# First complete raw-Bass version of the two-layer block: group norm, quantised low-pass filter, query mask, value gain, second group norm and 3x3 convolution on five engines with hand-written semaphores

A Trainium2 kernel in raw Bass, reviewed for correctness before it was run.

## The reference

~~~python
import numpy as np
import jax
import jax.numpy as jnp
def _softmax(x, axis=-1):
    return jax.nn.softmax(x, axis=axis)
def _gelu(x):
    return jax.nn.gelu(x, approximate=True)
def _silu(x):
    return jax.nn.silu(x)
def _sigmoid(x):
    return jax.nn.sigmoid(x)
def _layernorm(x, axis=-1, eps=1e-5):
    m = jnp.mean(x, axis=axis, keepdims=True)
    v = jnp.var(x, axis=axis, keepdims=True)
    return (x - m) / jnp.sqrt(v + eps)
def _scatter_add(tgt, idx, src, axis=0):
    return tgt.at[idx].add(src)
def _segment_sum(src, seg, n):
    return jax.ops.segment_sum(src, seg, n)
kernel_name = 'mk_conv_preact_d2_conv_nchw256_140a3e'
def setup_inputs(seed: int = 0):
    np.random.seed(seed)
    _w = jnp.asarray
    def _rec_inputs():
        import jax
        import jax.numpy as jnp
        _gk = jax.random.key(seed)
        x = -0.0006537 + 1.001 * jax.random.normal(jax.random.fold_in(_gk, 1), (1, 256, 96, 96), jnp.float32)
        return x
    x = _rec_inputs()
    def _L0_conv_setup():
        import jax, jax.numpy as jnp
        import numpy as np
        CUTOFF = 0.05
        def _freq_filter(x_chw, filter_type):
            x = jax.lax.stop_gradient(x_chw)
            C, H, W = x.shape
            a = jnp.abs(x)
            mn = a.min(axis=(1, 2), keepdims=True)
            ptp = a.max(axis=(1, 2), keepdims=True) - mn
            q = jnp.floor(255.0 * (a - mn) / ptp)
            f = jnp.fft.fftshift(jnp.fft.fft2(q), axes=(-2, -1))
            crow, ccol = (H // 2, W // 2)
            dr, dc = (int(CUTOFF * crow), int(CUTOFF * ccol))
            m = jnp.zeros((H, W), dtype=q.dtype)
            m = m.at[crow - dr:crow + dr, ccol - dc:ccol + dc].set(1.0)
            if filter_type == 'low_pass':
                m = 1.0 - m
            out = jnp.abs(jnp.fft.ifft2(jnp.fft.ifftshift(f * m, axes=(-2, -1))))
            return out.astype(x_chw.dtype)
        def _conv1x1(x, w, b):
            return jnp.einsum('oc,bchw->bohw', w, x) + b[None, :, None, None]
        key = jax.random.key(seed)
        ks = jax.random.split(key, 7)
        B, C, H, W = (1, 256, 96, 96)
        fuse = jax.random.normal(ks[0], (B, C, H, W), dtype=jnp.float32)
        s = 1.0 / np.sqrt(C)
        Wq = jax.random.normal(ks[1], (C, C), dtype=jnp.float32) * s
        bq = jax.random.normal(ks[2], (C,), dtype=jnp.float32) * 0.01
        Wk = jax.random.normal(ks[3], (C, C), dtype=jnp.float32) * s
        bk = jax.random.normal(ks[4], (C,), dtype=jnp.float32) * 0.01
        Wv = jax.random.normal(ks[5], (C, C), dtype=jnp.float32) * s
        bv = jax.random.normal(ks[6], (C,), dtype=jnp.float32) * 0.01
        return {'fuse': fuse, 'Wq': Wq, 'bq': bq, 'Wk': Wk, 'bk': bk, 'Wv': Wv, 'bv': bv}
    _L0_conv_all = _L0_conv_setup()
    _L0_conv_in = {k: v for k, v in _L0_conv_all.items() if k in ('Wq', 'bq', 'Wk', 'bk', 'Wv', 'bv', )}
    del _L0_conv_all
    def _L1_conv_setup():
        import jax, jax.numpy as jnp
        import numpy as np
        KERNEL = (3, 3)
        PADDING = (1, 1)
        STRIDE = (1, 1)
        IN_CHANNELS = 256
        OUT_CHANNELS = 256
        key = jax.random.key(seed)
        k1, k2 = jax.random.split(key)
        x = jax.random.normal(k1, (32, IN_CHANNELS, 56, 56), dtype=jnp.float32)
        w = jax.random.normal(k2, (IN_CHANNELS * KERNEL[0] * KERNEL[1], OUT_CHANNELS), dtype=jnp.float32) * 0.02
        return {'x': x, 'weight_matrix': w}
    _L1_conv_all = _L1_conv_setup()
    _L1_conv_in = {k: v for k, v in _L1_conv_all.items() if k in ('weight_matrix', )}
    del _L1_conv_all
    return {
        "x": x,
        "L0_conv_Wq": _L0_conv_in["Wq"],
        "L0_conv_bq": _L0_conv_in["bq"],
        "L0_conv_Wk": _L0_conv_in["Wk"],
        "L0_conv_bk": _L0_conv_in["bk"],
        "L0_conv_Wv": _L0_conv_in["Wv"],
        "L0_conv_bv": _L0_conv_in["bv"],
        "L1_conv_weight_matrix": _L1_conv_in["weight_matrix"],
    }
def reference(x, L0_conv_Wq, L0_conv_bq, L0_conv_Wk, L0_conv_bk, L0_conv_Wv, L0_conv_bv, L1_conv_weight_matrix):
    import jax
    import jax.numpy as jnp
    def _L0_conv_ref(fuse, Wq, bq, Wk, bk, Wv, bv):
        import jax, jax.numpy as jnp
        import numpy as np
        CUTOFF = 0.05
        def _freq_filter(x_chw, filter_type):
            x = jax.lax.stop_gradient(x_chw)
            C, H, W = x.shape
            a = jnp.abs(x)
            mn = a.min(axis=(1, 2), keepdims=True)
            ptp = a.max(axis=(1, 2), keepdims=True) - mn
            q = jnp.floor(255.0 * (a - mn) / ptp)
            f = jnp.fft.fftshift(jnp.fft.fft2(q), axes=(-2, -1))
            crow, ccol = (H // 2, W // 2)
            dr, dc = (int(CUTOFF * crow), int(CUTOFF * ccol))
            m = jnp.zeros((H, W), dtype=q.dtype)
            m = m.at[crow - dr:crow + dr, ccol - dc:ccol + dc].set(1.0)
            if filter_type == 'low_pass':
                m = 1.0 - m
            out = jnp.abs(jnp.fft.ifft2(jnp.fft.ifftshift(f * m, axes=(-2, -1))))
            return out.astype(x_chw.dtype)
        def _conv1x1(x, w, b):
            return jnp.einsum('oc,bchw->bohw', w, x) + b[None, :, None, None]
        B, C, H, W = fuse.shape
        scale = 1.0 / C ** 0.5
        FQ = jnp.broadcast_to(_freq_filter(fuse[0], 'high_pass'), fuse.shape)
        FK = jnp.broadcast_to(_freq_filter(fuse[0], 'low_pass'), fuse.shape)
        fuse_Query = _conv1x1(FQ, Wq, bq).reshape(B, C, H * W)
        fuse_Q_mask = fuse_Query.reshape(B * H, C * W)
        fuse_Query_t = jnp.transpose(fuse_Query, (0, 2, 1))
        fuse_Key = _conv1x1(FK, Wk, bk).reshape(B, C, H * W)
        Fuse_Q_mask = jnp.max(fuse_Q_mask, axis=0, keepdims=True)
        mask_KQ = jnp.einsum('bnc,bcm->bnm', fuse_Query_t, fuse_Key) * scale
        mask_KQ = jax.nn.softmax(mask_KQ, axis=0)
        mask_KQ = jnp.max(mask_KQ, axis=1)
        mask_KQ = mask_KQ.reshape(-1, W)
        mask_KQ = jnp.max(mask_KQ, axis=-1, keepdims=True)
        mask = (mask_KQ @ Fuse_Q_mask).reshape(B, C, H, W)
        fuse_Value = _conv1x1(fuse, Wv, bv)
        return fuse_Value + fuse_Value * mask
    def _L1_conv_ref(x, weight_matrix):
        import jax, jax.numpy as jnp
        import numpy as np
        KERNEL = (3, 3)
        PADDING = (1, 1)
        STRIDE = (1, 1)
        IN_CHANNELS = 256
        OUT_CHANNELS = 256
        kh, kw = KERNEL
        c_in = IN_CHANNELS
        c_out = weight_matrix.shape[1]
        w = weight_matrix.reshape(c_in, kh, kw, c_out).transpose(3, 0, 1, 2)
        out = jax.lax.conv_general_dilated(x, w, window_strides=STRIDE, padding=[(PADDING[0], PADDING[0]), (PADDING[1], PADDING[1])], dimension_numbers=('NCHW', 'OIHW', 'NCHW'))
        return out
    def _gn(v, G=32, eps=1e-5):
        B_, C_, H_, W_ = v.shape
        g = v.reshape(B_, G, C_ // G, H_, W_)
        m = jnp.mean(g, axis=(2, 3, 4), keepdims=True)
        s = jnp.var(g, axis=(2, 3, 4), keepdims=True)
        return ((g - m) / jnp.sqrt(s + eps)).reshape(v.shape)
    def _ln_c(v, eps=1e-6):
        m = jnp.mean(v, axis=1, keepdims=True)
        s = jnp.var(v, axis=1, keepdims=True)
        return (v - m) / jnp.sqrt(s + eps)
    def _ln_t(v, eps=1e-5):
        m = jnp.mean(v, axis=-1, keepdims=True)
        s = jnp.var(v, axis=-1, keepdims=True)
        return (v - m) / jnp.sqrt(s + eps)
    def _to_tokens(v):
        B_, C_, H_, W_ = v.shape
        return v.reshape(B_, C_, H_ * W_).transpose(0, 2, 1)
    def _from_tokens(t, like):
        B_, C_, H_, W_ = like.shape
        return t.transpose(0, 2, 1).reshape(B_, C_, H_, W_)
    x = x + _L0_conv_ref(_gn(x), L0_conv_Wq, L0_conv_bq, L0_conv_Wk, L0_conv_bk, L0_conv_Wv, L0_conv_bv)
    x = x + _L1_conv_ref(_gn(x), L1_conv_weight_matrix)
    return x
_drawn_inputs = setup_inputs
def setup_inputs(seed=0):
    import zlib
    import numpy as np
    out = dict(_drawn_inputs(seed))
    spreads = {}
    factors = {'L0_conv_bq': 8.0, 'L0_conv_bv': 5.405, 'L1_conv_weight_matrix': 6.83}
    for name, (base, spread) in spreads.items():
        noise = np.random.default_rng([zlib.crc32(name.encode()), seed]).standard_normal(out[name].shape)
        drawn = base * np.exp(spread * noise) if base else spread * noise
        out[name] = jnp.asarray(drawn.astype(out[name].dtype))
    for name, factor in factors.items():
        out[name] = (out[name] * factor).astype(out[name].dtype)
    return out
~~~

## The kernel

A first version; none has passed the check yet.

The kernel computes both residual layers in one launch. The softmax over a batch axis of size one is replaced by the constant one, so the key branch disappears. The 4x4 kept frequencies become a 25-term real basis: integer levels are projected with three exact bf16 table parts, and the field is rebuilt with a split float32r product. Chunks of 512 pixels are pipelined over two-slot rings between ScalarE, VectorE, TensorE and GpSimd. SBUF regions are reused from one phase to the next, and each engine counts its own semaphores.

~~~python
from contextlib import ExitStack
import numpy as np
import concourse.bass as bass
from concourse import mybir
ALU = mybir.AluOpType
ACT = mybir.ActivationFunctionType
AX = mybir.AxisListType
F32 = mybir.dt.float32
F32R = mybir.dt.float32r
BF16 = mybir.dt.bfloat16
U16 = mybir.dt.uint16
P = 128
C, H, W = 256, 96, 96
HALVES = C // P
PIX = H * W
TILES = PIX // P
CHUNK = 512
CHUNKS = PIX // CHUNK
CT = CHUNK // P
PAIRS = CHUNKS // 2
GROUPS = 32
GC = C // GROUPS
MODS = 8
NB = 25
QCOLS = C * W // P
ROUND = 2.0 ** 23
LOADS = 6
LOADW = PIX // LOADS
EPS = 1e-5
SBLK = 32
SK = 3 * SBLK
HP, WP = H + 2, W + 2
CR = 4
CCH = H // CR
CW = CR * W
def frequency_tables():
    def f32r(a):
        b = a.astype(np.float32).view(np.uint32).astype(np.uint64)
        b = (b + 0x7FF + ((b >> 12) & 1)) & 0xFFFFF000
        return b.astype(np.uint32).view(np.float32)
    def bf16_bits(a):
        b = a.astype(np.float32).view(np.uint32).astype(np.uint64)
        return ((b + 0x7FFF + ((b >> 16) & 1)) >> 16).astype(np.uint16)
    def bf16_value(bits):
        return (bits.astype(np.uint32) << 16).view(np.float32).astype(np.float64)
    def basis(n):
        a = 2 * np.pi * np.arange(n) / n
        return np.stack([np.ones(n), np.cos(a), np.sin(a), np.cos(2 * a), np.sin(2 * a)])
    bh, bw = basis(H), basis(W)
    fwd = np.einsum("ih,jw->hwij", bh, bw).reshape(PIX, NB)
    table = np.zeros((PIX, 3, SBLK), np.uint16)
    rest = fwd
    for part in range(3):
        bits = bf16_bits(rest)
        table[:, part, :NB] = bits
        rest = rest - bf16_value(bits)
    forward = np.ascontiguousarray(table.reshape(TILES, P, SK).transpose(1, 0, 2))
    def even(b):
        return np.stack([b[0], 2 * b[1], 2 * b[2], b[3], b[4]])
    def odd(b):
        z = np.zeros_like(b[0])
        return np.stack([z, z, z, -b[4], b[3]])
    eh, ew, oh, ow = even(bh), even(bw), odd(bh), odd(bw)
    prod = lambda a, b: np.einsum("ih,jw->ijhw", a, b).reshape(NB, PIX) / PIX
    inverse = np.zeros((SK, CHUNKS, 2, CHUNK), np.float32)
    for part, g in enumerate((prod(eh, ew) - prod(oh, ow), prod(eh, ow) + prod(oh, ew))):
        hi = f32r(g)
        lo = f32r(g - hi)
        for block, v in enumerate((hi, lo, hi)):
            inverse[block * SBLK:block * SBLK + NB, :, part, :] = v.reshape(NB, CHUNKS, CHUNK)
    return forward, np.ascontiguousarray(inverse)
def small_constants():
    out = np.zeros((P, 2 * P + SK), np.float32)
    out[:, :P] = np.eye(P)
    out[:, P:2 * P] = np.kron(np.eye(P // GC), np.full((GC, GC), 1.0 / GC))
    for a in range(3):
        for b in range(3):
            for r in range(NB):
                out[a * SBLK + r, 2 * P + b * SBLK + r] = 1.0
    return out
def peeled(eng, count, body):
    body(0, True)
    with eng.Fori(1, count) as i:
        body(i, False)
def build(nc, x, wqT, bq, wvT, bv, wconv, forward, inverse, consts, out):
    ctx = ExitStack()
    with ctx:
        def sb(name, shape, dt=F32):
            return ctx.enter_context(nc.sbuf_tensor(name, shape, dt))
        def sem(name):
            return ctx.enter_context(nc.semaphore(name))
        region_a = sb("region_a", [P, HALVES * HP * WP])
        xn = region_a[:, 0:HALVES * PIX].rearrange("p (a n) -> p a n", a=HALVES)
        padded = region_a[:, :].rearrange("p (a h w) -> p a h w", a=HALVES, h=HP)
        value = sb("value", [P, HALVES, PIX])
        region_w = sb("region_w", [P, HALVES * 9 * C])
        wc = region_w[:, :].rearrange("p (a t o) -> p a t o", a=HALVES, t=9)
        fwd_words = TILES * SK // 2
        fwd_u16 = region_w[:, 0:fwd_words].bitcast(U16)
        fwd_sb = region_w[:, 0:fwd_words].bitcast(BF16)
        qmax = region_w[:, fwd_words:fwd_words + MODS * TILES]
        mask_px = region_w[:, fwd_words + MODS * TILES:fwd_words + 2 * MODS * TILES]
        scratch = sb("scratch", [P, 6144])
        absx = scratch[:, 0:1024].rearrange("p (u n) -> p u n", u=2)
        level = scratch[:, 1024:2048].rearrange("p (u n) -> p u n", u=2)
        nearest = scratch[:, 2048:2560].bitcast(BF16).rearrange("p (u n) -> p u n", u=2)
        above = scratch[:, 2560:3072].bitcast(BF16).rearrange("p (u n) -> p u n", u=2)
        qT = scratch[:, 3072:3584].bitcast(BF16).rearrange("p (u n) -> p u n", u=2)
        wv_sb = scratch[:, 5632:6144].rearrange("p (a o) -> p a o", a=HALVES)
        bq_rows = scratch[:, 3584:3840]
        bq_rest = scratch[:, 3840:4096]
        sums_sb = scratch[:, 4096:4352]
        table_ring = sb("table_ring", [SK, 2, 2, CHUNK], F32R)
        sq_re = scratch[:, 0:1024].rearrange("p (u n) -> p u n", u=2)
        sq_im = scratch[:, 1024:2048].rearrange("p (u n) -> p u n", u=2)
        fq = scratch[:, 2048:4096].rearrange("p (u a n) -> p u a n", u=2, a=HALVES)
        x_ring = scratch[:, 0:2048].rearrange("p (u a n) -> p u a n", u=2, a=HALVES)
        mask_rep = scratch[:, 2048:3072].rearrange("p (u t g k) -> p u t g k", u=2, t=CT, k=MODS)
        wq_sb = sb("wq_sb", [P, HALVES, C])
        cst = sb("cst", [P, 2 * P + SK])
        ident, group_mean, stacker = cst[:, 0:P], cst[:, P:2 * P], cst[0:SK, 2 * P:2 * P + SK]
        ident_b = sb("ident_b", [P, 2, P], BF16)
        ones_b = sb("ones_b", [SK, P], BF16)
        bq_parts = sb("bq_parts", [SK, C], BF16)
        bq_cast = sb("bq_cast", [SK, C], BF16)
        stacked = sb("stacked", [SK, C], F32R)
        bv_sb = sb("bv_sb", [P, HALVES])
        stats = sb("stats", [P, HALVES, CHUNKS, 6])
        mv = sb("mv", [P, HALVES, 2])
        gn_t = sb("gn_t", [P, 8, HALVES])
        rstd = sb("rstd", [P, 2, HALVES])
        nbias = sb("nbias", [P, 2, HALVES])
        ext = sb("ext", [P, 2, CHUNKS])
        qz = sb("qz", [P, 6, HALVES])
        banks = [ctx.enter_context(nc.psum_tensor(f"bank{i}", [P, CHUNK], F32)) for i in range(4)]
        quad = ctx.enter_context(nc.psum_tensor("quad", [P, 4, CHUNK], F32))
        qT_ps = banks[0:2]
        sums_ps = banks[2]
        small_ps = banks[3]
        v_ps = quad
        field_ps = banks
        query_ps = quad
        mask_ps = banks[0:2]
        conv_ps = quad
        s_x = [[sem(f"x_in{a}_{i}") for i in range(LOADS)] for a in range(HALVES)]
        s_cst, s_wv, s_bias, s_fwd, s_wq, s_wc = (sem(n) for n in (
            "cst_in", "wv_in", "bias_in", "fwd_in", "wq_in", "wconv_in"))
        s_table = [sem("table_in0"), sem("table_in1")]
        s_xr = [sem("x_again0"), sem("x_again1")]
        dve_step = sem("dve_step")
        s_prep = sem("prep_done")
        s_gps = sem("group_psum")
        s_gin = sem("group_in")
        s_var = sem("variance_ready")
        s_std = sem("std_ready")
        s_norm = sem("norm_ready")
        s_xn = sem("xn_ready")
        s_ext = sem("extrema_ready")
        s_qz = sem("level_scale_ready")
        s_abs, s_level, s_near, s_quant = (sem(n) for n in (
            "abs_ready", "level_ready", "nearest_ready", "quantised"))
        s_T, s_qT, s_dft = sem("transposed"), sem("qT_ready"), sem("sums_added")
        s_v, s_vout = sem("v_product"), sem("v_ready")
        s_ssb, s_stack_ps, s_stack = (sem(n) for n in ("sums_copied", "sums_stacked_psum", "sums_stacked"))
        s_field, s_sq, s_pow, s_fq = (sem(n) for n in (
            "field_ready", "squares_ready", "power_ready", "fq_ready"))
        s_query, s_qmax = sem("query_ready"), sem("query_reduced")
        s_mask, s_rep, s_mT = sem("mask_ready"), sem("mask_spread"), sem("mask_transposed")
        s_gain, s_x1, s_stat2 = sem("gained"), sem("x1_ready"), sem("x1_counted")
        s_pad, s_rows = sem("pad_zero"), sem("rows_normalised")
        s_conv, s_out_sb, s_stored = sem("conv_ready"), sem("out_ready"), sem("out_stored")
        block = ctx.enter_context(nc.Block())
        def chunk(i, u):
            return bass.ds((2 * i + u) * CHUNK, CHUNK)
        @block.sync
        def _(sp):
            for a in range(HALVES):
                for i in range(LOADS):
                    sp.dma_start(xn[:, a, i * LOADW:(i + 1) * LOADW],
                                 x[a * P:(a + 1) * P, i * LOADW:(i + 1) * LOADW]).then_inc(s_x[a][i], 16)
                if a == 0:
                    sp.dma_start(cst[:, :], consts).then_inc(s_cst, 16)
            sp.dma_start(fwd_u16, forward.rearrange("p t k -> p (t k)")).then_inc(s_fwd, 16)
            sp.dma_start(wv_sb, wvT.rearrange("(a p) o -> p a o", p=P)).then_inc(s_wv, 16)
            sp.dma_start(wq_sb[:, :, :], wqT.rearrange("(a p) o -> p a o", p=P)).then_inc(s_wq, 16)
            sp.dma_start(bv_sb[:, :], bv).then_inc(s_bias, 16)
            sp.wait_ge(s_prep, 3)
            for r in range(3):
                sp.dma_start(bq_rows[r * SBLK:r * SBLK + 1, :], bq.rearrange("(a n) -> a n", a=1)
                             ).then_inc(s_bias, 16)
            def x_again(i, first):
                for u in range(2):
                    if not first:
                        sp.wait_ge(s_x1, 4 * i + 2 * u - 2)
                    sp.dma_start(x_ring[:, u], x.rearrange("(a p) n -> p a n", p=P)[:, :, chunk(i, u)]
                                 ).then_inc(s_xr[u], 16)
            sp.wait_ge(s_fq, 2 * CHUNKS)
            peeled(sp, PAIRS, x_again)
            sp.wait_ge(s_rep, CHUNKS)
            sp.dma_start(wc.rearrange("p a t o -> p a (t o)"),
                         wconv.rearrange("(a p) n -> p a n", p=P)).then_inc(s_wc, 16)
            with sp.Fori(0, CCH) as i:
                sp.wait_ge(s_out_sb, 2 * i + 2)
                sp.dma_start(out.rearrange("(a p) n -> p a n", p=P)[:, :, bass.ds(i * CW, CW)],
                             value[:, :, bass.ds(i * CW, CW)]).then_inc(s_stored, 16)
            sp.wait_ge(s_stored, 16 * CCH)
        @block.gpsimd
        def _(pool):
            pool.memset(bq_rows[0:SK, :], 0.0).then_inc(s_prep, 1)
            pool.memset(ones_b[:, :], 1.0).then_inc(s_prep, 1)
            pool.memset(bq_parts[:, :], 0.0).then_inc(s_prep, 1)
            def table(i, first):
                for u in range(2):
                    if not first:
                        pool.wait_ge(s_field, 4 * i + 2 * u - 2)
                    pool.dma_start(table_ring[:, u], inverse[:, bass.ds(2 * i + u, 1)].rearrange(
                        "k o f n -> k (o f) n")).then_inc(s_table[u], 16)
            peeled(pool, PAIRS, table)
            with pool.Fori(0, PAIRS) as i:
                for u in range(2):
                    pool.wait_ge(s_xr[u], 16 * (i + 1))
                    for a in range(HALVES):
                        pool.wait_ge(s_gain, 4 * i + 2 * u + a + 1)
                        v = value[:, a, chunk(i, u)]
                        pool.tensor_tensor(v, v, x_ring[:, u, a], ALU.add).then_inc(s_x1, 1)
            pool.memset(padded[:, :, 0, :], 0.0).then_inc(s_pad, 1)
            pool.memset(padded[:, :, HP - 1, :], 0.0).then_inc(s_pad, 1)
            pool.memset(padded[:, :, 1:HP - 1, 0:1], 0.0).then_inc(s_pad, 1)
            pool.memset(padded[:, :, 1:HP - 1, WP - 1:WP], 0.0).then_inc(s_pad, 1)
        @block.scalar
        def _(act):
            def std(n, lo, hi):
                act.wait_ge(s_var, n)
                act.activation(gn_t[:, 4, lo:hi], gn_t[:, 3, lo:hi], ACT.Sqrt).then_inc(s_std, 1)
            def normalise(a):
                act.wait_ge(s_norm, a + 1)
                with act.Fori(0, LOADS) as c:
                    v = xn[:, a, bass.ds(c * LOADW, LOADW)]
                    act.activation(v, v, ACT.Identity, bias=nbias[:, 0, a:a + 1],
                                   scale=rstd[:, 0, a:a + 1]).then_inc(s_xn, 1)
            def levels(a, n, i, first):
                for u in range(2):
                    act.activation(absx[:, u], xn[:, a, chunk(i, u)], ACT.Abs).then_inc(s_abs, 1)
                for u in range(2):
                    act.wait_ge(s_abs, 2 * n + u + 1)
                    if not first:
                        act.wait_ge(s_quant, 2 * n + u - 1)
                    act.activation(level[:, u], absx[:, u], ACT.Relu, bias=qz[:, 4, a:a + 1],
                                   scale=qz[:, 3, a:a + 1]).then_inc(s_level, 1)
            def qT_copy(n, first):
                for u in range(2):
                    act.wait_ge(s_T, 2 * n + u + 1)
                    if not first:
                        act.wait_ge(s_dft, 2 * n + u - 1)
                    act.activation(qT[:, u], qT_ps[u][:, :], ACT.Copy).then_inc(s_qT, 1)
            def v_copy(i):
                for u in range(2):
                    act.wait_ge(s_v, 2 * i + u + 1)
                    for m in range(HALVES):
                        act.activation(value[:, m, chunk(i, u)], v_ps[:, 2 * u + m], ACT.Identity,
                                       bias=bv_sb[:, m:m + 1]).then_inc(s_vout, 1)
            std(1, 0, 1)
            normalise(0)
            std(2, 1, 2)
            normalise(1)
            act.wait_ge(s_qz, 1)
            levels(0, 0, 0, True)
            levels(0, 1, 1, False)
            qT_copy(0, True)
            with act.Fori(2, PAIRS) as i:
                levels(0, i, i, False)
                qT_copy(i - 1, False)
            qT_copy(PAIRS - 1, False)
            act.wait_ge(s_qz, 2)
            act.wait_ge(s_bias, 16 * 4)
            levels(1, PAIRS, 0, False)
            with act.Fori(1, PAIRS) as i:
                levels(1, i + PAIRS, i, False)
                v_copy(i - 1)
                qT_copy(i + (PAIRS - 1), False)
            v_copy(PAIRS - 1)
            qT_copy(2 * PAIRS - 1, False)
            def squares(n, a):
                act.wait_ge(s_field, n + 1)
                act.activation(sq_im[:, a], field_ps[2 * a + 1][:, :], ACT.Square).then_inc(s_sq, 1)
                act.activation(sq_re[:, a], field_ps[2 * a][:, :], ACT.Square).then_inc(s_sq, 1)
            def root(i, u, a, first):
                act.wait_ge(s_pow, 4 * i + 2 * u + a + 1)
                if not first:
                    act.wait_ge(s_query, 2 * i + u - 1)
                act.activation(fq[:, u, a], sq_re[:, a], ACT.Sqrt).then_inc(s_fq, 1)
            def moduli(i, first, last=False):
                for u in range(2):
                    for a in range(HALVES):
                        root(i, u, a, first)
                        if u == 0 or not last:
                            squares(4 * i + 2 * u + a + 2, a)
            squares(0, 0)
            squares(1, 1)
            moduli(0, True)
            with act.Fori(1, PAIRS - 1) as i:
                moduli(i, False)
            moduli(PAIRS - 1, False, True)
            def spread(i, first):
                for u in range(2):
                    if not first:
                        act.wait_ge(s_mT, 2 * i + u - 1)
                    src = mask_px[:, bass.ds((2 * i + u) * CT * MODS, CT * MODS)].rearrange(
                        "p (t g k) -> p t g k", t=CT, g=1).broadcast_to([P, CT, P // MODS, MODS])
                    act.activation(mask_rep[:, u], src, ACT.Copy).then_inc(s_rep, 1)
            act.wait_ge(s_mask, 1)
            peeled(act, PAIRS, spread)
            std(3, 0, 2)
            act.wait_ge(s_norm, 3)
            act.wait_ge(s_pad, 4)
            with act.Fori(0, CCH) as i:
                for a in range(HALVES):
                    act.activation(padded[:, a, bass.ds(i * CR + 1, CR), 1:W + 1],
                                   value[:, a, bass.ds(i * CW, CW)].rearrange("p (h w) -> p h w", w=W),
                                   ACT.Identity, bias=nbias[:, 1, a:a + 1],
                                   scale=rstd[:, 1, a:a + 1]).then_inc(s_rows, 1)
        @block.tensor
        def _(pe):
            def group_sums(n, lo, hi):
                pe.wait_ge(s_gin, 2 * n + 1)
                pe.matmul(small_ps[:, 8 * n:8 * n + hi - lo], group_mean, mv[:, lo:hi, 0],
                          start=True, stop=True).then_inc(s_gps, 1)
                pe.wait_ge(s_gin, 2 * n + 2)
                pe.matmul(small_ps[:, 8 * n + 4:8 * n + 4 + hi - lo], group_mean, gn_t[:, 2, lo:hi],
                          start=True, stop=True).then_inc(s_gps, 1)
            def transposes(n, first):
                for u in range(2):
                    pe.wait_ge(s_quant, 2 * n + u + 1)
                    if not first:
                        pe.wait_ge(s_qT, 2 * n + u - 1)
                    for t in range(CT):
                        o = qT_ps[u][:, t * P:(t + 1) * P]
                        pe.matmul(o, nearest[:, u, t * P:(t + 1) * P], ident_b[:, 0, :], start=True, stop=False)
                        last = pe.matmul(o, above[:, u, t * P:(t + 1) * P], ident_b[:, 1, :],
                                         start=False, stop=True)
                    last.then_inc(s_T, 1)
            def sums(a, n, i, start=False, stop=False):
                for u in range(2):
                    pe.wait_ge(s_qT, 2 * n + u + 1)
                    for t in range(CT):
                        last = pe.matmul(sums_ps[0:SK, a * P:(a + 1) * P],
                                         fwd_sb[:, bass.ds(((2 * i + u) * CT + t) * SK, SK)],
                                         qT[:, u, t * P:(t + 1) * P],
                                         start=start and u == 0 and t == 0,
                                         stop=stop and u == 1 and t == CT - 1)
                    last.then_inc(s_dft, 1)
            def v_product(i, first):
                for u in range(2):
                    for m in range(HALVES):
                        if not first:
                            pe.wait_ge(s_vout, 4 * i + 2 * u + m - 3)
                        for k in range(HALVES):
                            last = pe.matmul(v_ps[:, 2 * u + m], wv_sb[:, k, m * P:(m + 1) * P],
                                             xn[:, k, chunk(i, u)], start=k == 0, stop=k == HALVES - 1)
                    last.then_inc(s_v, 1)
            pe.wait_ge(s_cst, 16)
            group_sums(0, 0, 1)
            group_sums(1, 1, 2)
            pe.wait_ge(s_prep, 4)
            pe.wait_ge(s_fwd, 16)
            transposes(0, True)
            transposes(1, False)
            sums(0, 0, 0, start=True)
            with pe.Fori(2, PAIRS) as i:
                transposes(i, False)
                sums(0, i - 1, i - 1)
            sums(0, PAIRS - 1, PAIRS - 1, stop=True)
            pe.wait_ge(s_wv, 16)
            pe.wait_ge(s_xn, 2 * LOADS)
            v_product(0, True)
            transposes(PAIRS, False)
            v_product(1, False)
            transposes(PAIRS + 1, False)
            sums(1, PAIRS, 0, start=True)
            with pe.Fori(2, PAIRS) as i:
                v_product(i, False)
                transposes(i + PAIRS, False)
                sums(1, i + (PAIRS - 1), i - 1)
            sums(1, 2 * PAIRS - 1, PAIRS - 1, stop=True)
            pe.wait_ge(s_ssb, 1)
            pe.matmul(small_ps[0:SK, 0:C], stacker, sums_sb[0:SK, :], start=True, stop=True).then_inc(s_stack_ps, 1)
            def fields(i, u, first):
                pe.wait_ge(s_table[u], 16 * (i + 1))
                for a in range(HALVES):
                    if not first:
                        pe.wait_ge(s_sq, 8 * i + 4 * u + 2 * a - 2)
                    for part in range(2):
                        last = pe.matmul(field_ps[2 * a + part][:, :], stacked[:, a * P:(a + 1) * P],
                                         table_ring[:, u, part], start=True, stop=True)
                    last.then_inc(s_field, 1)
            def query(i, u, first):
                pe.wait_ge(s_fq, 4 * i + 2 * u + 2)
                if not first:
                    pe.wait_ge(s_qmax, 2 * i + u - 1)
                for t in range(CT):
                    o = query_ps[:, 2 * u + t // 2, (t % 2) * C:(t % 2 + 1) * C]
                    for a in range(HALVES):
                        pe.matmul(o, fq[:, u, a, t * P:(t + 1) * P], wq_sb[:, a, :], start=a == 0, stop=False)
                    last = pe.matmul(o, ones_b[:, :], bq_parts[:, :], start=False, stop=True)
                last.then_inc(s_query, 1)
            pe.wait_ge(s_stack, 1)
            pe.wait_ge(s_wq, 16)
            pe.wait_ge(s_vout, 2 * CHUNKS)
            fields(0, 0, True)
            fields(0, 1, False)
            query(0, 0, True)
            fields(1, 0, False)
            query(0, 1, True)
            with pe.Fori(1, PAIRS - 1) as i:
                fields(i, 1, False)
                query(i, 0, False)
                fields(i + 1, 0, False)
                query(i, 1, False)
            fields(PAIRS - 1, 1, False)
            query(PAIRS - 1, 0, False)
            query(PAIRS - 1, 1, False)
            def mask_transposes(i, first):
                for u in range(2):
                    pe.wait_ge(s_rep, 2 * i + u + 1)
                    if not first:
                        pe.wait_ge(s_gain, 4 * i + 2 * u - 2)
                    for t in range(CT):
                        last = pe.transpose(mask_ps[u][:, t * P:(t + 1) * P],
                                            mask_rep[:, u, t].rearrange("p g k -> p (g k)"), ident)
                    last.then_inc(s_mT, 1)
            peeled(pe, PAIRS, mask_transposes)
            group_sums(2, 0, 2)
            def conv(i, u, first, rows):
                pe.wait_ge(s_rows, rows)
                for m in range(HALVES):
                    if not first:
                        pe.wait_ge(s_out_sb, 4 * i + 2 * u + m - 3)
                    for k in range(HALVES):
                        for tap in range(9):
                            last = pe.matmul(conv_ps[:, 2 * u + m, 0:CW], wc[:, k, tap, m * P:(m + 1) * P],
                                             padded[:, k, bass.ds((2 * i + u) * CR + tap // 3, CR),
                                                    tap % 3:tap % 3 + W],
                                             start=k == 0 and tap == 0, stop=k == HALVES - 1 and tap == 8)
                    last.then_inc(s_conv, 1)
            pe.wait_ge(s_wc, 16)
            pe.wait_ge(s_pad, 4)
            conv(0, 0, True, 4)
            conv(0, 1, True, 6)
            with pe.Fori(1, CCH // 2 - 1) as i:
                conv(i, 0, False, 4 * i + 4)
                conv(i, 1, False, 4 * i + 6)
            conv(CCH // 2 - 1, 0, False, 2 * CCH)
            conv(CCH // 2 - 1, 1, False, 2 * CCH)
        @block.vector
        def _(dve):
            steps = [0]
            def step(ins):
                steps[0] += 1
                ins.then_inc(dve_step, 1)
                dve.wait_ge(dve_step, steps[0])
            def group_norm(layer, n, lo, hi):
                w = hi - lo
                row = [gn_t[:, j, lo:hi] for j in range(8)]
                for a in range(lo, hi):
                    ins = dve.bn_aggr(mv[:, a, :], stats[:, a].rearrange("p c s -> p (c s)"))
                ins.then_inc(s_gin, 1)
                dve.wait_ge(s_gin, 2 * n + 1)
                dve.wait_ge(s_gps, 2 * n + 1)
                mean = small_ps[:, 8 * n:8 * n + w]
                step(dve.tensor_tensor(row[0], mv[:, lo:hi, 0], mean, ALU.subtract))
                step(dve.tensor_copy(row[1], mean))
                step(dve.tensor_tensor(row[2], row[0], row[0], ALU.mult))
                dve.tensor_tensor(row[2], row[2], mv[:, lo:hi, 1], ALU.add).then_inc(s_gin, 1)
                dve.wait_ge(s_gps, 2 * n + 2)
                dve.tensor_scalar(row[3], small_ps[:, 8 * n + 4:8 * n + 4 + w], EPS, None, ALU.add
                                  ).then_inc(s_var, 1)
                dve.wait_ge(s_std, n + 1)
                dve.wait_ge(s_var, n + 1)
                step(dve.reciprocal(row[5], row[4]))
                step(dve.tensor_tensor(row[6], row[5], row[5], ALU.mult))
                step(dve.tensor_tensor(row[6], row[6], row[3], ALU.mult))
                step(dve.tensor_scalar(row[6], row[6], -0.5, 1.5, ALU.mult, ALU.add))
                step(dve.tensor_tensor(rstd[:, layer, lo:hi], row[5], row[6], ALU.mult))
                dve.scalar_tensor_tensor(nbias[:, layer, lo:hi], row[1], -1.0, rstd[:, layer, lo:hi],
                                         ALU.mult, ALU.mult).then_inc(s_norm, 1)
            def half_stats(a):
                for i in range(LOADS):
                    dve.wait_ge(s_x[a][i], 16)
                    for j in range(LOADW // CHUNK):
                        ins = dve.bn_stats(stats[:, a, i * (LOADW // CHUNK) + j],
                                           xn[:, a, i * LOADW + j * CHUNK:i * LOADW + (j + 1) * CHUNK])
                step(ins)
            def extrema(a):
                with dve.Fori(0, LOADS) as c:
                    dve.wait_ge(s_xn, c + (1 + a * LOADS))
                    for j, op in enumerate((ALU.max, ALU.min)):
                        dve.tensor_reduce(ext[:, j, bass.ds(c, 1)], xn[:, a, bass.ds(c * LOADW, LOADW)], AX.X, op,
                                          apply_absolute_value=True).then_inc(s_ext, 1)
                dve.wait_ge(s_ext, 2 * LOADS * (a + 1))
                z = [qz[:, j, a:a + 1] for j in range(6)]
                step(dve.tensor_reduce(z[0], ext[:, 0, 0:LOADS], AX.X, ALU.max))
                step(dve.tensor_reduce(z[1], ext[:, 1, 0:LOADS], AX.X, ALU.min))
                step(dve.tensor_tensor(z[2], z[0], z[1], ALU.subtract))
                step(dve.reciprocal(z[5], z[2]))
                step(dve.tensor_scalar(z[3], z[5], 255.0 * (1.0 + 2.0 ** -22), None, ALU.mult))
                dve.scalar_tensor_tensor(z[4], z[1], -1.0, z[3], ALU.mult, ALU.mult).then_inc(s_qz, 1)
            def quantise(n, first):
                for u in range(2):
                    dve.wait_ge(s_level, 2 * n + u + 1)
                    if not first:
                        dve.wait_ge(s_T, 2 * n + u - 1)
                    dve.tensor_scalar(nearest[:, u], level[:, u], ROUND, -ROUND, ALU.add, ALU.add
                                      ).then_inc(s_near, 1)
                for u in range(2):
                    dve.wait_ge(s_near, 2 * n + u + 1)
                    dve.tensor_tensor(above[:, u], level[:, u], nearest[:, u], ALU.is_lt).then_inc(s_quant, 1)
            half_stats(0)
            group_norm(0, 0, 0, 1)
            half_stats(1)
            group_norm(0, 1, 1, 2)
            for j, sign in enumerate((1.0, -1.0)):
                ins = dve.tensor_scalar(ident_b[:, j], ident, sign, None, ALU.mult)
            ins.then_inc(s_prep, 1)
            extrema(0)
            peeled(dve, PAIRS, quantise)
            extrema(1)
            with dve.Fori(PAIRS, 2 * PAIRS) as n:
                quantise(n, False)
            dve.wait_ge(s_bias, 16 * 4)
            for part in range(3):
                rows = slice(part * SBLK, part * SBLK + 1)
                src = bq_rows if part == 0 else bq_rest
                step(dve.tensor_copy(bq_cast[:, :], src[0:SK, :]))
                step(dve.tensor_copy(bq_parts[rows, :], bq_cast[rows, :]))
                if part < 2:
                    step(dve.tensor_tensor(bq_rest[0:SK, :], src[0:SK, :], bq_cast[:, :], ALU.subtract))
            dve.wait_ge(s_dft, 4 * PAIRS)
            dve.tensor_copy(sums_sb[0:SK, :], sums_ps[0:SK, 0:C]).then_inc(s_ssb, 1)
            dve.wait_ge(s_stack_ps, 1)
            step(dve.tensor_copy(stacked[:, :], small_ps[0:SK, 0:C]))
            lo = slice(2 * SBLK, SK)
            dve.tensor_tensor(stacked[lo, :], small_ps[lo, 0:C], stacked[lo, :].bitcast(F32), ALU.subtract
                              ).then_inc(s_stack, 1)
            def power(n, a):
                dve.wait_ge(s_sq, 2 * n + 2)
                dve.tensor_tensor(sq_re[:, a], sq_re[:, a], sq_im[:, a], ALU.add).then_inc(s_pow, 1)
            def query_max(i, u):
                dve.wait_ge(s_query, 2 * i + u + 1)
                src = query_ps[:, 2 * u:2 * u + 2, :].rearrange("p b (t c k) -> p k (b t) c", t=2, k=MODS)
                dst = qmax.rearrange("p (k t) -> p k t", k=MODS)[:, :, bass.ds((2 * i + u) * CT, CT)]
                dve.tensor_reduce(dst, src, AX.X, ALU.max).then_inc(s_qmax, 1)
            power(0, 0)
            power(1, 1)
            with dve.Fori(0, PAIRS - 1) as i:
                for u in range(2):
                    for a in range(HALVES):
                        power(4 * i + 2 * u + a + 2, a)
                    query_max(i, u)
            for a in range(HALVES):
                power(4 * (PAIRS - 1) + a + 2, a)
            query_max(PAIRS - 1, 0)
            query_max(PAIRS - 1, 1)
            dve.wait_ge(s_qmax, CHUNKS)
            for r in range(1, MODS * TILES // QCOLS):
                step(dve.tensor_tensor(qmax[:, 0:QCOLS], qmax[:, 0:QCOLS], qmax[:, r * QCOLS:(r + 1) * QCOLS],
                                       ALU.max))
            by_tile = mask_px.rearrange("p (t k) -> p k t", k=MODS)
            for k in range(MODS):
                t = 0
                while t < TILES:
                    col = (TILES * k + t) % QCOLS
                    n = min(TILES - t, QCOLS - col)
                    ins = dve.tensor_copy(by_tile[:, k, t:t + n], qmax[:, col:col + n])
                    t += n
            ins.then_inc(s_mask, 1)
            def gain(i, u, a):
                v = value[:, a, chunk(i, u)]
                dve.scalar_tensor_tensor(v, mask_ps[u][:, :], 1.0, v, ALU.add, ALU.mult).then_inc(s_gain, 1)
            def x1_stats(i, u):
                for a in range(HALVES):
                    dve.wait_ge(s_x1, 4 * i + 2 * u + a + 1)
                    dve.bn_stats(stats[:, a, bass.ds(2 * i + u, 1)].rearrange("p o s -> p (o s)"),
                                 value[:, a, chunk(i, u)]).then_inc(s_stat2, 1)
            def gains(i, u):
                dve.wait_ge(s_mT, 2 * i + u + 1)
                for a in range(HALVES):
                    gain(i, u, a)
            gains(0, 0)
            with dve.Fori(0, PAIRS - 1) as i:
                gains(i, 1)
                x1_stats(i, 0)
                gains(i + 1, 0)
                x1_stats(i, 1)
            gains(PAIRS - 1, 1)
            x1_stats(PAIRS - 1, 0)
            x1_stats(PAIRS - 1, 1)
            dve.wait_ge(s_stat2, 2 * CHUNKS)
            group_norm(1, 2, 0, 2)
            with dve.Fori(0, CCH // 2) as i:
                for u in range(2):
                    for m in range(HALVES):
                        dve.wait_ge(s_conv, 4 * i + 2 * u + m + 1)
                        o = value[:, m, bass.ds((2 * i + u) * CW, CW)]
                        dve.tensor_tensor(o, o, conv_ps[:, 2 * u + m, 0:CW], ALU.add).then_inc(s_out_sb, 1)
def kernel(x, L0_conv_Wq, L0_conv_bq, L0_conv_Wk, L0_conv_bk, L0_conv_Wv, L0_conv_bv, L1_conv_weight_matrix):
    import concourse.bacc as bacc
    from concourse.bass_utils import run_bass_kernel_spmd
    forward, inverse = frequency_tables()
    arrays = {
        "x": np.ascontiguousarray(np.asarray(x).reshape(C, PIX)),
        "wqT": np.ascontiguousarray(np.asarray(L0_conv_Wq).T),
        "bq": np.asarray(L0_conv_bq),
        "wvT": np.ascontiguousarray(np.asarray(L0_conv_Wv).T),
        "bv": np.ascontiguousarray(np.asarray(L0_conv_bv).reshape(HALVES, P).T),
        "wconv": np.ascontiguousarray(np.asarray(L1_conv_weight_matrix).reshape(C, 9 * C)),
        "forward": forward,
        "inverse": inverse,
        "consts": small_constants(),
    }
    nc = bacc.Bacc("TRN2", target_bir_lowering=False, num_devices=1)
    aps = {n: nc.dram_tensor(n, a.shape, mybir.dt.from_np(a.dtype), kind="ExternalInput").ap()
           for n, a in arrays.items()}
    out = nc.dram_tensor("out", (C, PIX), F32, kind="ExternalOutput").ap()
    build(nc, **aps, out=out)
    got = run_bass_kernel_spmd(nc, [arrays], core_ids=[0])
    return got.results[0]["out"].reshape(1, C, H, W)
~~~

## The check

The check is the build for the chip, then a run in the instruction-level simulator with its race detector on. The run must end, and the outputs must be finite and agree with the reference within bounds. The ways it can end:

A. it passes
B. a data race: two accesses to the same memory (SBUF, PSUM or DRAM) that nothing orders, a PSUM bank conflict among them
C. a semaphore race: a wait that different increments can meet, or an increment or clear that is not ordered with a wait and can change what the wait sees
D. deadlock or hang: instructions wait on each other for ever, whether the build finds the cycle, the simulator stops, or the run times out
E. NaN or inf turns up in an output or on the way
F. wrong values: finite, but they differ from the reference by more than the check allows
G. a read of memory that was never written or still holds another tile's data, or an access out of bounds
H. the build refuses the kernel: no space, an operand or instruction that the hardware rules do not allow, or a check of the builder such as low-precision accumulation
I. the chip stops the program with an error

## The review, before the run

**Space.** The SBUF tensors sum to about 209,200 bytes per partition, under the roughly 208 KiB (212,992 bytes) that the Trainium skill's SBUF page calls usable. `region_w` is filled exactly: 3456 + 576 + 576 = 4608 words. PSUM is four single banks plus `quad`, eight in all.

**Quantise pipeline.**
- The ring waits are `s_T >= 2n+u-1`, `s_quant >= 2n+u-1`, `s_qT >= 2n+u-1` and `s_dft >= 2n+u-1`. Each names the previous use of the same slot.
- PE runs `transposes(i)` before `sums(i-1)`, and ACT runs `levels(i)` before `qT_copy(i-1)`. Walking trips 0, 1, 2, 8, 9, 10 and 17 finds no cycle.
- `v_product` waits `4i+2u+m-3`, which is exactly `v_copy(i-1,u,m)`.

**Field and query pipeline.**
- `s_sq >= 8i+4u+2a-2` is two squares for each field up to n-2.
- `power` covers n = 0..35, and `s_fq` ends at 36 as SP expects.
- Query banks `2u` and `2u+1` are released by `s_qmax`, and no two engines share a bank unordered.

**Mask, gain and convolution.**
- `s_gain >= 4i+2u-2` frees `mask_ps[u]`, and `s_x1 >= 4i+2u-2` frees `x_ring[:, u]`.
- Convolution chunk c needs normalised chunks 0 to c+1, that is 2(c+2) rows of `s_rows`. The code has 4, 6, `4*i+4`, `4*i+6`, then 48.
- The output waits `2*i+2` match `s_out_sb`.

**Region reuse.**
- `fq` over `bq_rows`/`qT`, `x_ring` over the squares, `wc` over the forward table and `padded` over `xn` are all ordered through semaphore chains.
- ACT reuses `absx` and `sq_re` after its own earlier reads by engine order alone. That is write-after-read in a FIFO engine. Same-engine reads of fresh results do have waits (`s_abs`, `s_near`, `step`).

**DMA semaphores.** Input loads have one semaphore each. `s_table` and `s_xr` are split by slot, and reissue follows consumption. `s_bias` has four DMAs and is awaited only at the full 64.

**PSUM accumulation.** `sums_ps` starts once per half, and half 0 is complete before half 1's start clears the bank's bits. The PSUM page of the Trainium skill makes that safe. The remaining groups in a bank run one after another.

**Numerics.**
- Rounding with 2^23 plus the `is_lt` correction gives floor, and integers up to 255 are exact in bf16.
- The kernel 1 + 2cos + cos2 - i sin2 matches `even` and `odd`.
- The mask index (72k+t) mod 192 matches the reference reshape.
- The float32r table is cast by a GpSimd DMA, which may cast.

**Least trusted: `s_prep`.** This is the only semaphore with two producing engines. GpSimd adds three increments (`bq_rows`, `ones_b`, `bq_parts`). VectorE adds a fourth after writing `ident_b`.

PE's `pe.wait_ge(s_prep, 4)` needs all four and is sound. SP's `sp.wait_ge(s_prep, 3)` is a partial count.

It can be met by three GpSimd increments, or by two from GpSimd and one from VectorE. Before `ident_b`, VectorE has waited only on x loads, `s_gps`, `s_std` and its own counters. None of these chains passes through GpSimd or through SP's wait, because SP issued the loads before that wait.

The VectorE increment is therefore unordered both with the third GpSimd increment and with SP's wait.

The data would survive. `bq_rows` is GpSimd's first memset, and `bq_parts` is also ordered through PE's wait for 4. In time, GpSimd almost surely finishes first. A detector that checks what can satisfy a wait, rather than what did, should still report it. A separate semaphore for VectorE's increment would remove the ambiguity.

**Residual doubts.** These are builder details: the convolution output `[P, 384]` against a `[P, 4, 96]` moving operand, and the float32r operand rules.

Chances: A 0.28, B 0.09, C 0.42, D 0.03, E 0.01, F 0.06, G 0.02, H 0.08, I 0.01.

Forecast: C

## The result

The version failed with a semaphore race.

~~~text
SemaphoreRace: DVE (I-1867) increments semaphore 123:prep_done from 3 to 4 and is not ordered after SP (I-70)'s wait for it >= 3, which can be met by Pool (I-127) (incremented it to 1), Pool (I-128) (incremented it to 2), Pool (I-129) (incremented it to 3) and also by Pool (I-127) (incremented it to 1), Pool (I-128) (incremented it to 2) and this update: on hardware the wait may pass after either.
~~~

## The repair

A later version passed the same check. Against the failing version:

~~~diff
--- before.py
+++ after.py
@@ -149,6 +149,7 @@
         s_xr = [sem("x_again0"), sem("x_again1")]
         dve_step = sem("dve_step")
         s_prep = sem("prep_done")
+        s_ident = sem("bf16_identities")
         s_gps = sem("group_psum")
         s_gin = sem("group_in")
         s_var = sem("variance_ready")
@@ -240,6 +241,8 @@
                                    scale=rstd[:, 0, a:a + 1]).then_inc(s_xn, 1)
             def levels(a, n, i, first):
                 for u in range(2):
+                    if not first:
+                        act.wait_ge(s_level, 2 * n + u - 1)
                     act.activation(absx[:, u], xn[:, a, chunk(i, u)], ACT.Abs).then_inc(s_abs, 1)
                 for u in range(2):
                     act.wait_ge(s_abs, 2 * n + u + 1)
@@ -280,9 +283,11 @@
                 qT_copy(i + (PAIRS - 1), False)
             v_copy(PAIRS - 1)
             qT_copy(2 * PAIRS - 1, False)
-            def squares(n, a):
+            def squares(n, a, first=False):
                 act.wait_ge(s_field, n + 1)
                 act.activation(sq_im[:, a], field_ps[2 * a + 1][:, :], ACT.Square).then_inc(s_sq, 1)
+                if not first:
+                    act.wait_ge(s_fq, n - 1)
                 act.activation(sq_re[:, a], field_ps[2 * a][:, :], ACT.Square).then_inc(s_sq, 1)
             def root(i, u, a, first):
                 act.wait_ge(s_pow, 4 * i + 2 * u + a + 1)
@@ -295,8 +300,8 @@
                         root(i, u, a, first)
                         if u == 0 or not last:
                             squares(4 * i + 2 * u + a + 2, a)
-            squares(0, 0)
-            squares(1, 1)
+            squares(0, 0, True)
+            squares(1, 1, True)
             moduli(0, True)
             with act.Fori(1, PAIRS - 1) as i:
                 moduli(i, False)
@@ -361,7 +366,7 @@
             pe.wait_ge(s_cst, 16)
             group_sums(0, 0, 1)
             group_sums(1, 1, 2)
-            pe.wait_ge(s_prep, 4)
+            pe.wait_ge(s_ident, 1)
             pe.wait_ge(s_fwd, 16)
             transposes(0, True)
             transposes(1, False)
@@ -520,7 +525,7 @@
             group_norm(0, 1, 1, 2)
             for j, sign in enumerate((1.0, -1.0)):
                 ins = dve.tensor_scalar(ident_b[:, j], ident, sign, None, ALU.mult)
-            ins.then_inc(s_prep, 1)
+            ins.then_inc(s_ident, 1)
             extrema(0)
             peeled(dve, PAIRS, quantise)
             extrema(1)
~~~

## Which parts matter

Each of these was run through the same check:

- only the part of the repair at lines 283 to 286 (from `def squares(n, a):`) of the failing version: was refused by the build ("ValueError: I-460: sem-ge-imm wait on semaphore #147 (fq_ready) compares with -1, which the hardware reads as unsigned 4294967295. A wait value must be between 0 and 2147483647. /   line 627, in kernel: got = run_bass_kernel_spmd(nc, [arrays], core_ids=[0])")
- the repair without its part at lines 243 to 243 (from `act.activation(absx[:, u], xn[:, a, chunk(i, u)], ACT.Abs).then_inc(s_`) of the failing version: failed with a data race ("RaceCondition: Single-core race (core 0) / WRITE(scratch) without proper synchronization with prior op READ(scratch) which is Activation instruction #17, but this WRITE is only synchronized with Activation instructions through #16. / Prior Instruction I-264 : ACT Activation wait:S[abs_ready]>=1 out=[dt.float32@scratch_set+1024:[[6144, 128], [1, 512]]] in=[dt.float32@scratch_set:[[6144, 128], [1, 512]], dt.float32@qz_set+8:[[12, 128], [1, 1]], dt.float32@qz_set+6:[[12, 128], [1, 1]], 0] func=ActivationFunctionType.Relu  update:S[level_ready]++1")
- the repair without its part at lines 298 to 299 (from `squares(0, 0)`) of the failing version: was refused by the build ("ValueError: I-468: sem-ge-imm wait on semaphore #148 (fq_ready) compares with -1, which the hardware reads as unsigned 4294967295. A wait value must be between 0 and 2147483647. /   line 630, in kernel: got = run_bass_kernel_spmd(nc, [arrays], core_ids=[0])")
- the repair without its part at lines 364 to 364 (from `pe.wait_ge(s_prep, 4)`) of the failing version: deadlocked ("DeadlockException: Deadlock detected! / simulate(): machine quiescent with 8 timeline(s) still parked — deadlock: /   core 0 I-1947: parked on SemWait { wait: SyncWait { sync_type: semaphore, id: 137, ant_name: Some("transposed"), wait_mode: sem_ge_reg, wait_value: None, wait_reg: Some("DVE_tmp_1944") }, receive_overhead_ns: 7 }")
- only the part of the repair at lines 152 to 152 (from `s_gps = sem("group_psum")`) of the failing version: failed with a semaphore race, as before
- only the part of the repair at lines 243 to 243 (from `act.activation(absx[:, u], xn[:, a, chunk(i, u)], ACT.Abs).then_inc(s_`) of the failing version: failed with a semaphore race, as before

## Why

**The fault.** One semaphore, `s_prep`, has two producing engines, and one consumer waits for a partial count of it.

- GpSimd adds three increments, on the memsets of `bq_rows`, `ones_b` and `bq_parts`.
- VectorE adds a fourth with `ins.then_inc(s_prep, 1)` after it writes `ident_b`.
- PE waits for all four with `pe.wait_ge(s_prep, 4)`, which only one set of increments can meet.
- SP waits with `sp.wait_ge(s_prep, 3)` before it loads `bq` into `bq_rows`. Any three of the four reach that value.

**How the message arises.** Before its increment VectorE waits on the x loads, `s_gps`, `s_std` and its own counters. SP issues the x loads and `cst` ahead of its wait, so no chain puts VectorE's increment after that wait. None passes through GpSimd's memsets either.

In the run GpSimd counted to 3 and VectorE then took the semaphore from 3 to 4. The tool names the other possibility: two GpSimd increments and VectorE's also make 3, so the wait does not show which three events happened.

**What removes it.** Three lines belong together: the declaration of `s_ident`, `ins.then_inc(s_ident, 1)` on VectorE, and `pe.wait_ge(s_ident, 1)` on PE. GpSimd is then the only producer of `s_prep`, and 3 means all three memsets. This is a cure, because the ambiguity is gone.

PE no longer waits on `s_prep` at all. Its later reads of `ones_b` and `bq_parts` stay ordered through SP's wait, the `bq` loads, `s_bias` at 64, VectorE and `s_ssb`.

The declaration alone left the race as before. Leaving out only PE's changed wait deadlocked. In code order PE stands at `pe.wait_ge(s_prep, 4)` before `transposes(0, True)`, and `s_prep` now stops at 3. VectorE, in `quantise`, then waits for `s_T`. The first trip of its loop, n = 1 and u = 0, needs 1, and PE never supplies it. That matches the parked wait on `transposed`.

**What has another purpose.** The `s_level` wait before the Abs has nothing to do with `s_prep`. Alone, it left the semaphore race as before. It cures a second fault in the failing version: the repair without it failed with a data race on `scratch`.

The cited Relu reads `absx[:, 0]` and waits for `abs_ready` >= 1, so it is u = 0 of `levels(0, 0, 0, True)`. ACT's earlier activations are 1 + 6 + 1 + 6 = 14, the two Abs are 15 and 16, and this Relu is 17. ACT's last wait on itself, `s_abs` >= 2, covers only 16. The next Abs into `absx[:, 0]` is therefore not ordered after the read.

The `s_fq` wait in `squares` has the same shape: `sq_re` is rewritten after `root` read it. Its `first` flag is needed, since n = 0 gives n - 1 = -1. Both runs that had the wait without `squares(0, 0, True)` were refused by the build for that value.

**Not settled.** The three `s_ident` lines without the two waits on ACT were not run. Nor was the repair with `squares` left wholly unchanged, so no run shows the checker objecting to `sq_re`.

## On a chip

By the code, probably no wrong data here: any three increments include at least two of GpSimd's, and `bq_rows`, the only one of its three buffers that SP's DMA writes, is its first memset. The chip could pass the wait before the `bq_parts` memset had finished, but VectorE's writes to `bq_parts` also stand behind PE's wait for 4. This rests on reading the code; no run on a chip is shown.

## The review in hindsight

The forecast was right, and the deciding step was to count producers: "This is the only semaphore with two producing engines." It then listed what VectorE had waited on before `ident_b` and found no path to SP's wait. It named the same alternative set of increments as the tool, and proposed the separate semaphore that the repair uses.

There is one real flaw. Under region reuse it called safe that "ACT reuses `absx` and `sq_re` after its own earlier reads by engine order alone. That is write-after-read in a FIFO engine." It assumed that program order on one engine satisfies the race detector. The run without the `s_level` wait shows that it does not for `absx`.

The code held a hint. ACT waits on its own `s_abs` before the Relu, yet nothing on ACT waits for the Relu's own `s_level` before the next Abs into the same slot. The place called for a higher chance of B as a second fault behind the first. For `sq_re` no run decides.

## What to carry to other kernels

For every semaphore with more than one producing engine, list which subsets of increments can reach each waited value. For a partial count, check whether any set of increments other than the intended one can reach it; where one can, give each producer its own semaphore and move every consumer's count with it, since a wait left at the old total deadlocks. Treat reuse of a buffer on a single engine other than TensorE as needing a wait or an explicit drain too: this detector refused an Abs that overwrote what an earlier activation on the same engine had read. When such a wait is written with an index minus a constant, check the first trip, because a negative constant wait value is refused by the build.
